# Graph layer with typed-edge attention, relational mean messages and gated output

A Trainium2 kernel in raw Bass, and a series of changes to it. Each change is traced through the code, then its result is given.

The kernel runs one program per engine inside a single Block and orders them only with semaphores. SP streams 72 weight pieces through the `SLOTS` ring in `raw`: `raw_landed` tells TensorE that a piece is there, and `piece_used` tells SP that its slot is free. TensorE turns tiles, multiplies the pieces into `acc`, and uses `turn` and `side` for edge keys, codes, scores, mixed values and message sums. VectorE forms the layer norm, one-hot edges, softmax sums and bias additions, ScalarE copies PSUM out and evaluates exponentials and tanh, and GpSimd builds constants and the edge mask. Several early buffers, such as `row_i`, `row_h` and `rel_hot`, borrow bytes of tensors that are filled much later.

## The inputs

The reference program's inputs, by name, type and shape:

~~~text
x: float32 [96, 1024]
src: int32 [1632]
dst: int32 [1632]
edge_type_5: int32 [1632]
edge_type_8: int32 [1632]
L0_gnn_edge_type_weights: float32 [4]
L0_gnn_wq: float32 [1024, 1024]
L0_gnn_bq: float32 [1024]
L0_gnn_wk: float32 [1024, 1024]
L0_gnn_bk: float32 [1024]
L0_gnn_wv: float32 [1024, 1024]
L0_gnn_bv: float32 [1024]
L0_gnn_wiq: float32 [1024, 1024]
L0_gnn_biq: float32 [1024]
L0_gnn_wik: float32 [1024, 1024]
L0_gnn_bik: float32 [1024]
L0_gnn_wiv: float32 [1024, 1024]
L0_gnn_biv: float32 [1024]
L0_gnn_wo: float32 [1024, 1024]
L0_gnn_bo: float32 [1024]
L1_gnn_weight: float32 [8, 1024, 1024]
L1_gnn_root: float32 [1024, 1024]
L1_gnn_bias: float32 [1024]
L1_gnn_w_gate: float32 [2048, 1024]
L1_gnn_b_gate: float32 [1024]
~~~

## The kernel

This version passes the check below. Parts that the changes do not touch are left out, as marked.

~~~python
from contextlib import ExitStack
import numpy as np
import concourse.bass as bass
from concourse import mybir
F32 = mybir.dt.float32
F32R = mybir.dt.float32r
F16 = mybir.dt.float16
I32 = mybir.dt.int32
ALU = mybir.AluOpType
ACT = mybir.ActivationFunctionType
AX = mybir.AxisListType
P = 128
LN_EPS = 1e-5
NO_EDGE = -1e30
WQ, WK, WIQ, WIK, WV, WIV, WO, ROOT, REL0 = range(9)
RELATIONS = 8
WG_X, WG_U = REL0 + RELATIONS, REL0 + RELATIONS + 1
PIECES = 4
SEQUENCE = [WQ, WK, WIQ, WIK, WV, WIV, WO, ROOT, WG_X, *range(REL0, REL0 + RELATIONS), WG_U]
KINDS = [0, 2, 1, 3]
KINDS_WIV = [0, 1, 2, 3]
SLOTS = 10
PACK = 2048
def kind_of(n):
    return (KINDS_WIV if SEQUENCE[n // PIECES] == WIV else KINDS)[n % PIECES]
def transfers(n):
    if n == 0:
        return [slice(0, P)]
    return [slice(j, P, 4) for j in range(4)]
def landed(n):
    return 16 * sum(len(transfers(i)) for i in range(n % SLOTS, n + 1, SLOTS))
B_Q, B_K, B_IQ, B_IK, B_V, B_IV, B_O, B_U, B_Z = range(9)
TAKEN = [WQ, WK, WIQ, WIK, WV, WIV, WO, REL0 + RELATIONS - 1]
def gnn_kernel(nc, x, weights, biases, edge_columns, edge_rows, type_weights, out):
    N, D = x.shape
    C = D // P
    HALF = D // 2
    CH = C // 2
    R = RELATIONS
    HEADS = 16
    HD = D // HEADS
    HH = HEADS // 2
    HQ = HH // 2
    EP = edge_columns.shape[0]
    EC = edge_columns.shape[1] // 4
    E = EP * EC
    BANK_CHUNKS = EC // 4
    SCALE = float(HD) ** -0.5
    N_PIECES = PIECES * len(SEQUENCE)
    TW = N * CH
    NB = biases.shape[0]
# ... lines 52 to 54 left out
    with ExitStack() as ctx:
        def sb(name, shape, dt=F32):
            return ctx.enter_context(nc.sbuf_tensor(name, shape, dt))
        def sem(name):
            return ctx.enter_context(nc.semaphore(name))
# ... lines 60 to 90 left out
        bias_cols = sb("bias_cols", [P, NB * C])
        ident = sb("ident", [P, P])
        ones = sb("ones", [P, P], F32R)
        pow_args = sb("pow_args", [N, 2])
        stats = sb("stats", [N, 2, 6])
        ones_f = sb("ones_f", [N, P])
        moments = sb("moments", [N, 4])
        row_max = sb("row_max", [N, HEADS])
        row_sum = sb("row_sum", [N, HEADS])
        row_inv = sb("row_inv", [N, HEADS])
        edge_i = sb("edge_i", [EP, 4 * EC], I32)
        edge_f = sb("edge_f", [EP, 4 * EC])
        edge_tmp = sb("edge_tmp", [EP, 8 * EC])
        key_mul = sb("key_mul", [2, EP], F16)
        node_iota = sb("node_iota", [EP, TW], F16)
        src_hot = sb("src_hot", [EP, EC, N], F16)
        dst_hot = sb("dst_hot", [EP, EC, N], F16)
        base_i = sb("base_i", [EP, EC], I32)
        tw_in = sb("tw_in", [N, 4])
        tw = sb("tw", [N, 16])
        mask = sb("mask", [N, N])
        mask_t = sb("mask_t", [N, 4, N])
        code_i = sb("code_i", [N, N], I32)
        code_f = sb("code_f", [N, N])
        code_m = sb("code_m", [N, 2, N])
        row_i = mean[0:2, :, :].rearrange("p c n -> p (c n)").bitcast(I32)[:, 0:E]
        row_h = out_rows[0:2, :].bitcast(F16)[:, 0:E]
        iota_i = per_count[0:EP, 0:TW].bitcast(I32)
        same_key = v2[0:EP, :].bitcast(F16)[:, 0:EC * EP].rearrange("p (c e) -> p c e", e=EP)
        rel_hot = mean[0:EP, :, :].rearrange("p c n -> p (c n)").bitcast(F16)[:, 0:EC * TW]\
            .rearrange("p (e n) -> p e n", n=TW)
        acc = [ctx.enter_context(nc.psum_tensor(f"acc{i}", [P, 2, HALF], F32)) for i in range(2)]
        turn = ctx.enter_context(nc.psum_tensor("turn", [P, 2, HALF], F32))
        side = ctx.enter_context(nc.psum_tensor("side", [P, 2, HALF], F32))
# ... lines 125 to 133 left out
        vec = sem("vec")
        pool = sem("pool")
        x_turned = sem("x_turned")
        x_biased = sem("x_biased")
        bias_turned = sem("bias_turned")
        bias_ready = sem("bias_ready")
        moments_ready = sem("moments_ready")
        scale_ready = sem("scale_ready")
        diag_ready = sem("diag_ready")
        scale_shown = sem("scale_shown")
        scale_taken = sem("scale_taken")
        h_scaled = sem("h_scaled")
        normed = sem("normed")
        h_turned = sem("h_turned")
        h_ready = sem("h_ready")
        taken = sem("taken")
        edges_ready = sem("edges_ready")
        row_ready = sem("row_ready")
        iota_made = sem("iota_made")
        iota_ready = sem("iota_ready")
        keys_shown = sem("keys_shown")
        keys_compared = sem("keys_compared")
        same_masked = sem("same_masked")
        dup_found = sem("dup_found")
        code_ready = sem("code_ready")
# ... lines 159 to 214 left out
        def edges(k):
            return edge_f[:, k * EC:(k + 1) * EC]
# ... lines 217 to 219 left out
        def first_piece(m):
            return PIECES * SEQUENCE.index(m)
        def done_at(m, b):
            return first_piece(m) + (2 + 2 * b if m == WIV else 3 + b)
        def taken_at(m, b):
            return 2 * TAKEN.index(m) + b + 1
        def bank(t, b):
            return t[:, b, 0:TW]
        def half(t, b):
            return t[:, b * TW:(b + 1) * TW]
        def cols(t, b):
            return t[:, b * HALF:(b + 1) * HALF]
        def fourth(t, q):
            return t[:, q * D // 4:(q + 1) * D // 4]
        def h_turn(q):
            return (turn, acc[1])[q // 2][:, q % 2, 0:2 * N]
        def by_chunk(ap):
            return ap.rearrange("p (c n) -> p c n", n=N)
        def bias_of(m, b):
            at = m * C + b * CH
            return bias_cols[:, at:at + CH].rearrange("p (c a) -> p c a", a=1).to_broadcast([P, CH, N])
        block = ctx.enter_context(nc.Block())
        @block.sync
        def _(sp):
            def fetch(n):
                where = PIECES * SEQUENCE[n // PIECES] + kind_of(n)
                if n >= SLOTS:
                    sp.wait_ge(piece_used, n - SLOTS + 1)
                for part in transfers(n):
                    sp.dma_start(raw[part, n % SLOTS, :], weights[where, part]).then_inc(raw_landed[n % SLOTS], 16)
            sp.dma_start(cols(x_sb, 0), cols(x, 0)).then_inc(x_landed[0], 16)
            for n in range(N_PIECES):
                fetch(n)
            sp.wait_ge(out_first, 2)
            sp.dma_start(cols(out, 0), cols(out_rows, 0)).then_inc(out_landed, 16)
            sp.wait_ge(out_last, 1)
            sp.dma_start(out[:, D - P:D], out_rows[:, D - P:D]).then_inc(out_landed, 16)
            sp.wait_ge(out_landed, 48)
        @block.gpsimd
        def _(gp):
            own = [0]
            def step(ins):
                own[0] += 1
                ins.then_inc(pool, 1)
                gp.wait_ge(pool, own[0])
            step(gp.memset(ident[:, :], 0.0))
            gp.affine_select(out=ident[:, :], in_=ident[:, :], compare_op=ALU.not_equal, fill=1.0, base=0,
                             pattern=[[-1, P]], channel_multiplier=1).then_inc(consts_ready, 1)
            gp.memset(ones[:, :].bitcast(F32), 1.0).then_inc(consts_ready, 1)
            gp.memset(ones_f[:, :], 1.0).then_inc(consts_ready, 1)
            gp.memset(inv_width[:, :], 1.0 / D).then_inc(consts_ready, 1)
            gp.memset(pow_args[:, 0:1], LN_EPS).then_inc(consts_ready, 1)
            gp.memset(pow_args[:, 1:2], -0.5).then_inc(consts_ready, 1)
            gp.iota(iota_i, [[1, TW]], base=0, channel_multiplier=0).then_inc(iota_made, 1)
            gp.wait_ge(consts_ready, 6)
            def inverse_root():
                gp.tensor_tensor(moments[:, 3:4], moments[:, 2:3], pow_args[:, 1:2],
                                 ALU.pow).then_inc(scale_ready, 1)
            gp.wait_ge(moments_ready, 1)
            step(gp.tensor_tensor(moments[:, 2:3], moments[:, 1:2], pow_args[:, 0:1], ALU.add))
            inverse_root()
            step(gp.memset(key_mul[:, :], 1.0))
            gp.memset(key_mul[0:1, :], float(N)).then_inc(edges_ready, 1)
            gp.wait_ge(edges_landed, 16)
            step(gp.tensor_copy(edge_f[:, :], edge_i[:, :]))
            step(gp.tensor_scalar(zero_f, src_f, float(N), None, ALU.mult))
            gp.tensor_tensor(key_f, zero_f, dst_f, ALU.add).then_inc(edges_ready, 1)
            step(gp.tensor_scalar(upper_f, type8_f, float(R // 2), float(R // 2), ALU.is_ge, ALU.mult))
            gp.tensor_scalar(rel_step_f, upper_f, (PACK - 1) / (R // 2), 1.0, ALU.mult, ALU.add).then_inc(edges_ready, 1)
            step(gp.tensor_tensor(dup_f, type8_f, upper_f, ALU.subtract))
            step(gp.tensor_scalar(dup_f, dup_f, float(N), None, ALU.mult))
            gp.tensor_tensor(rel_key_f, dup_f, dst_f, ALU.add).then_inc(edges_ready, 1)
            step(gp.tensor_scalar(zero_f, type5_f, 0.0, 4.0, ALU.is_equal, ALU.mult))
            step(gp.tensor_tensor(code_e, type5_f, zero_f, ALU.add))
# ... lines 294 to 297 left out
            gp.affine_select(out=same_key[:, :, :], in_=same_key[:, :, :], compare_op=ALU.is_gt, fill=0.0,
                             base=0, pattern=[[0, EC], [1, EP]], channel_multiplier=-1).then_inc(same_masked, 1)
            gp.wait_ge(dup_found, 1)
            step(gp.tensor_scalar(zero_f, dup_f, 0.0, None, ALU.is_equal))
            gp.tensor_tensor(code_e, code_e, zero_f, ALU.mult).then_inc(code_ready, 1)
            gp.wait_ge(code_decoded, 1)
            gp.wait_ge(type_w_ready, 1)
            step(gp.tensor_scalar(code_m[:, 0, :], code_f[:, :], 0.0, 4.0, ALU.is_equal, ALU.mult))
            step(gp.tensor_tensor(code_m[:, 1, :], code_m[:, 0, :], ident[0:N, 0:N], ALU.mult))
            step(gp.tensor_tensor(code_m[:, 0, :], code_f[:, :], code_m[:, 1, :], ALU.add))
            gp.tensor_scalar(mask[:, :], code_m[:, 0, :], 0.0, NO_EDGE, ALU.is_equal, ALU.mult).then_inc(pool, 1)
            for k in range(4):
                gp.tensor_scalar(mask_t[:, k, :], code_m[:, 0, :], float(k + 1), tw[:, 12 + k:13 + k],
                                 ALU.is_equal, ALU.mult).then_inc(pool, 1)
            own[0] += 5
            gp.wait_ge(pool, own[0])
            for k in range(3):
                step(gp.tensor_tensor(mask[:, :], mask[:, :], mask_t[:, k, :], ALU.add))
            gp.tensor_tensor(mask[:, :], mask[:, :], mask_t[:, 3, :], ALU.add).then_inc(mask_ready, 1)
            gp.wait_ge(var_ready, 1)
            inverse_root()
            gp.wait_ge(per_count_ready, 4)
            for c in range(C):
                gp.wait_ge(sums_taken, c + 1)
                gp.tensor_tensor(mean[:, c, TW:2 * TW], mean[:, c, TW:2 * TW], half(per_count, 1),
                                 ALU.mult).then_inc(mean_later, 1)
        @block.scalar
        def _(act):
            act.dma_start(cols(x_sb, 1), cols(x, 1)).then_inc(x_landed[1], 16)
            act.dma_start(bias_rows[:, :], biases.rearrange("m (c p) -> (m c) p", p=P)).then_inc(bias_landed, 16)
            act.dma_start(row_i, edge_rows).then_inc(rows_landed, 16)
            act.dma_start(edge_i[:, :], edge_columns).then_inc(edges_landed, 16)
            act.dma_start(tw_in[:, :], type_weights.to_broadcast([N, 4])).then_inc(types_landed, 16)
            act.wait_ge(bias_turned, 1)
            act.activation(bias_cols[:, :], acc[1][:, 1, 0:NB * C], ACT.Copy).then_inc(bias_ready, 1)
            for q in range(4):
                act.wait_ge(h_turned, q + 1)
                act.activation(rT[:, 2 * q * N:2 * (q + 1) * N], h_turn(q), ACT.Copy).then_inc(h_ready, 1)
            act.wait_ge(rows_landed, 16)
            act.activation(row_h, row_i, ACT.Copy).then_inc(row_ready, 1)
            act.wait_ge(iota_made, 1)
            act.activation(node_iota[:, :], iota_i, ACT.Copy).then_inc(iota_ready, 1)
            act.wait_ge(types_landed, 16)
            act.activation(tw[:, 0:4], tw_in[:, :], ACT.Abs).then_inc(soft, 1)
            act.activation(tw[:, 8:12], tw_in[:, :], ACT.Relu).then_inc(soft, 1)
# ... lines 343 to 346 left out
            def exponentials(h):
                act.wait_ge(shifted, h + 1)
                span = attn[:, h * HH * N:(h + 1) * HH * N]
                act.activation(span, span, ACT.Exp).then_inc(exp_ready, 1)
            def take_v2(b):
                act.wait_ge(v2_turned, b + 1)
                act.activation(cols(v2, b)[0:N, :], acc[0][0:N, b, :], ACT.Copy).then_inc(v2_ready, 1)
            def take_mix(b):
                act.wait_ge(mixed, b + 1)
                act.activation(half(hT, b), bank(turn, b), ACT.Copy).then_inc(mix_ready, 1)
            exponentials(0)
            exponentials(1)
# ... lines 359 to 367 left out
            act.wait_ge(counts_split, 1)
            act.activation(half(counts, 0), packed_low[:, :], ACT.Copy).then_inc(counts_taken, 1)
            act.wait_ge(counts_split, 2)
            act.activation(half(counts, 1), packed_high[:, :], ACT.Copy, scale=1.0 / PACK).then_inc(counts_taken, 1)
            act.wait_ge(totals_shown, 1)
            act.activation(per_count[:, :].rearrange("p (b n) -> p b n", b=2), side[:, :, 0:TW],
                           ACT.Copy).then_inc(totals_taken, 1)
            for b in range(2):
                act.wait_ge(rows_turned, b + 1)
                act.activation(cols(msgs[0], b), turn[0:N, b, :], ACT.Copy).then_inc(msgs_high, 1)
            for c in range(C):
                act.wait_ge(sums_shown, 2 * c + 2)
                act.activation(mean[:, c, TW:2 * TW], bank((turn, side)[c % 2], 1), ACT.Copy).then_inc(sums_taken, 1)
            for b in range(2):
                act.wait_ge(taken, taken_at(TAKEN[-1], b))
                act.activation(half(gateT, b), half(uT, b), ACT.Tanh).then_inc(tanh_ready, 1)
            act.wait_ge(out_turned, 1)
            act.activation(fourth(out_rows, 0), turn[0:N, 0, 0:D // 4], ACT.Copy).then_inc(out_first, 1)
            act.wait_ge(out_turned, 2)
            act.activation(out_rows[:, HALF:D - P], turn[0:N, 1, 0:3 * P], ACT.Copy).then_inc(out_ready, 1)
            act.wait_ge(out_ready, 1)
            act.dma_start(out[:, HALF:D - P], out_rows[:, HALF:D - P]).then_inc(out_landed, 16)
            act.wait_ge(out_landed, 48)
        @block.vector
        def _(dve):
            own = [0]
            def step(ins):
                own[0] += 1
                ins.then_inc(vec, 1)
                dve.wait_ge(vec, own[0])
            def take(m, b, dst, bias):
                dve.wait_ge(piece_used, done_at(m, b))
                a = acc[1 if SEQUENCE.index(m) % 2 or m >= ROOT else 0]
                dve.tensor_tensor(by_chunk(half(dst, b)), by_chunk(bank(a, b)), bias_of(bias, b),
                                  ALU.add).then_inc(taken, 1)
            def take_both(m, dst, bias):
                for b in range(2):
                    take(m, b, dst, bias)
            def aggregate():
                own[0] += 2
                dve.wait_ge(vec, own[0])
                return dve.bn_aggr(moments[:, 0:2], stats[:, :, :])
            for b in range(2):
                dve.wait_ge(x_landed[b], 16)
                dve.bn_stats(stats[:, b, :], cols(x_sb, b)).then_inc(vec, 1)
            aggregate().then_inc(moments_ready, 1)
            dve.wait_ge(moments_ready, 1)
            for q in range(4):
                dve.tensor_scalar(fourth(rows, q), fourth(x_sb, q), moments[:, 0:1], 0.0,
                                  ALU.subtract, ALU.max).then_inc(normed, 1)
            dve.wait_ge(scale_ready, 1)
            dve.tensor_scalar(scale_diag[:, :], ident[0:N, 0:N], moments[:, 3:4], None,
                              ALU.mult).then_inc(diag_ready, 1)
            dve.wait_ge(bias_ready, 1)
            for b in range(2):
                dve.wait_ge(x_turned, b + 1)
                dve.tensor_tensor(by_chunk(half(xT, b)), by_chunk(bank(side, b)), bias_of(B_O, b),
                                  ALU.add).then_inc(x_biased, 1)
            def compare_keys(r):
                dve.wait_ge(keys_shown, r + 1)
                if r == 0:
                    dve.wait_ge(edges_ready, 2)
                shown = (turn, side)[r]
                for b in range(2):
                    c = (2 * r + b) * BANK_CHUNKS
                    key = key_f[:, c:c + BANK_CHUNKS].rearrange("p (c a) -> p c a", a=1)
                    dve.tensor_tensor(same_key[:, c:c + BANK_CHUNKS, :],
                                      shown[0:EP, b, 0:BANK_CHUNKS * EP].rearrange("p (c e) -> p c e", e=EP),
                                      key.to_broadcast([EP, BANK_CHUNKS, EP]),
                                      ALU.is_equal).then_inc(keys_compared, 1)
            def one_hot(dst, node, done):
                dve.tensor_tensor(dst[:, :, :],
                                  node_iota[:, 0:N].rearrange("p (a n) -> p a n", a=1).to_broadcast([EP, EC, N]),
                                  node.rearrange("p (c a) -> p c a", a=1).to_broadcast([EP, EC, N]),
                                  ALU.is_equal).then_inc(done, 1)
# ... lines 443 to 449 left out
            for b in range(2):
                dve.tensor_tensor(by_chunk(half(hT, b)), by_chunk(half(rT, b)), scale_of_chunks,
                                  ALU.mult).then_inc(h_scaled, 1)
            def take_scaled(m, b, dst, bias):
                dve.wait_ge(piece_used, done_at(m, b))
                step(dve.tensor_tensor(by_chunk(half(dst, b)), by_chunk(bank(acc[0], b)), scale_of_chunks, ALU.mult))
                dve.tensor_tensor(by_chunk(half(dst, b)), by_chunk(half(dst, b)), bias_of(bias, b),
                                  ALU.add).then_inc(taken, 1)
            dve.wait_ge(iota_ready, 1)
            one_hot(src_hot, src_f, src_hot_ready)
            one_hot(dst_hot, dst_f, dst_equal)
            take_scaled(WQ, 0, qT, B_Q)
            dve.wait_ge(same_masked, 1)
            dve.tensor_reduce(dup_f, same_key[:, :, :], AX.X, ALU.max).then_inc(dup_found, 1)
            take_scaled(WQ, 1, qT, B_Q)
            dve.wait_ge(code_ready, 1)
# ... lines 466 to 470 left out
            def take_codes(r):
                dve.wait_ge(codes_shown, r + 1)
                dve.tensor_reduce(code_m[:, r, :],
                                  (side, turn)[r][0:N, :, 0:TW].rearrange("p b (c d) -> p d b c", d=N), AX.XY,
                                  ALU.max).then_inc(codes_taken, 1)
            def rel_one_hot(c):
                dve.tensor_scalar(rel_hot[:, c, :], node_iota[:, :], rel_key_f[:, c:c + 1], rel_step_f[:, c:c + 1],
                                  ALU.is_equal, ALU.mult).then_inc(rel_hot_ready, 1)
# ... lines 479 to 493 left out
            def head_rows(h):
                return attn[:, h * HH * N:(h + 1) * HH * N].rearrange("p (j m) -> p j m", m=N)
            def spread(t, h):
                return t[:, h * HH:(h + 1) * HH].rearrange("p (j a) -> p j a", a=1).to_broadcast([N, HH, N])
# ... lines 498 to 512 left out
            def divide_by_sums(h):
                dve.wait_ge(exp_ready, h + 1)
                span = slice(h * HH, (h + 1) * HH)
                step(dve.tensor_reduce(row_sum[:, span], head_rows(h), AX.X, ALU.add))
                dve.reciprocal(row_inv[:, span], row_sum[:, span]).then_inc(inv_ready, 1)
                dve.wait_ge(inv_ready, h + 1)
                dve.tensor_tensor(head_rows(h), head_rows(h), spread(row_inv, h), ALU.mult).then_inc(probs_ready, 1)
# ... lines 520 to 526 left out
            def squares(t, i, j):
                return t[32 * i:32 * (i + 1), :].rearrange("p (j m) -> p j m", m=N)[:, :, 32 * j:32 * (j + 1)]
# ... lines 529 to 535 left out
            def sum_chunks(to, src, done):
                dve.tensor_reduce(chunk_sum[:, to, :], src.rearrange("p (c n) -> p n c", n=N), AX.X,
                                  ALU.add).then_inc(done, 1)
            sum_chunks(0, xT, vec)
            own[0] += 1
            for b in range(2):
                dve.wait_ge(piece_used, done_at(WO, b))
                if b == 0:
                    sum_chunks(1, bank(acc[0], b), vec)
                    own[0] += 1
                    dve.wait_ge(vec, own[0])
                    dve.tensor_tensor(chunk_sum[:, 0, :], chunk_sum[:, 0, :], chunk_sum[:, 1, :],
                                      ALU.add).then_inc(chunks_summed, 1)
                else:
                    sum_chunks(2, bank(acc[0], b), chunks_summed)
                dve.tensor_tensor(half(xT, b), bank(acc[0], b), half(xT, b), ALU.add).then_inc(taken, 1)
            dve.wait_ge(taken, taken_at(WO, 1))
            dve.wait_ge(mean_shown, 1)
# ... lines 554 to 564 left out
            dve.wait_ge(var_shown, 1)
            dve.tensor_scalar(moments[:, 2:3], turn[0:N, 1, 0:1], LN_EPS, None, ALU.add).then_inc(var_ready, 1)
            dve.wait_ge(scale_ready, 2)
            dve.tensor_scalar(x1_diag[:, :], ident[0:N, 0:N], moments[:, 3:4], None,
                              ALU.mult).then_inc(x1_diag_ready, 1)
            dve.wait_ge(x1_scale_shown, 1)
            step(dve.tensor_copy(x1_scale[:, :], turn[:, 1, 0:N]))
            x1_scales = x1_scale[:, :].rearrange("p (a n) -> p a n", a=1).to_broadcast([P, CH, N])
            dve.wait_ge(r_ready, 2)
            for b in range(2):
                dve.tensor_tensor(by_chunk(half(h2T, b)), by_chunk(half(hT, b)), x1_scales,
                                  ALU.mult).then_inc(h2_ready, 1)
            dve.wait_ge(totals_taken, 1)
            step(dve.tensor_scalar(per_count[:, :], per_count[:, :], 1.0, None, ALU.max))
            def invert_counts(q):
                span = per_count[:, q * 2 * N:(q + 1) * 2 * N]
                dve.reciprocal(span, span).then_inc(per_count_ready, 1)
            def take_root(b):
                dve.wait_ge(piece_used, done_at(ROOT, b))
                step(dve.tensor_tensor(by_chunk(half(uT, b)), by_chunk(bank(acc[1], b)), x1_scales, ALU.mult))
                dve.tensor_tensor(by_chunk(half(uT, b)), by_chunk(half(uT, b)), bias_of(B_U, b),
                                  ALU.add).then_inc(root_taken, 1)
            invert_counts(0)
            for b in range(2):
                dve.wait_ge(msgs_high, b + 1)
                dve.tensor_tensor(cols(msgs[1], b), turn[0:N, b, :], cols(msgs[0], b).bitcast(F32),
                                  ALU.subtract).then_inc(msgs_low, 1)
            take_root(0)
            invert_counts(1)
            take_root(1)
            dve.wait_ge(per_count_ready, 2)
            def take_sums(c):
                dve.wait_ge(sums_shown, 2 * c + 1)
                dve.tensor_tensor(mean[:, c, 0:TW], bank((turn, side)[c % 2], 0), half(per_count, 0),
                                  ALU.mult).then_inc(mean_ready, 1)
            for c in range(C):
                take_sums(c)
            invert_counts(2)
            invert_counts(3)
            for b in range(2):
                dve.wait_ge(piece_used, done_at(WG_X, b))
                dve.tensor_tensor(by_chunk(half(outT, b)), by_chunk(bank(acc[0], b)), bias_of(B_Z, b),
                                  ALU.add).then_inc(z_taken, 1)
            for b in range(2):
                dve.tensor_tensor(half(baseT, b), half(xT, b), half(h2T, b), ALU.add).then_inc(vec, 1)
            own[0] += 2
            dve.wait_ge(root_taken, 2)
            for b in range(2):
                dve.wait_ge(piece_used, done_at(TAKEN[-1], b))
                dve.tensor_tensor(half(uT, b), bank(acc[1], b), half(uT, b), ALU.add).then_inc(taken, 1)
            dve.wait_ge(z_taken, 2)
            for b in range(2):
# ... lines 617 to 620 left out
            def make_out(z, first, chunks):
                span = slice(first * N, (first + chunks) * N)
                step(dve.tensor_tensor(outT[:, span], z, gateT[:, span], ALU.mult))
                dve.tensor_tensor(outT[:, span], outT[:, span], baseT[:, span], ALU.add).then_inc(out_made, 1)
            dve.wait_ge(piece_used, done_at(WG_U, 0))
            make_out(bank(acc[0], 0), 0, CH)
            dve.wait_ge(z_shown, 1)
# ... lines 628 to 632 left out
            dve.wait_ge(out_turned, 1)
            dve.tensor_copy(fourth(out_rows, 1), acc[1][0:N, 1, 0:D // 4]).then_inc(out_first, 1)
            dve.wait_ge(out_turned, 3)
            dve.tensor_copy(out_rows[:, D - P:D], acc[1][0:N, 0, 0:P]).then_inc(out_last, 1)
        @block.tensor
        def _(pe):
            def piece(n, moving, a, opens=True, closes=True):
                s, kind = n % SLOTS, kind_of(n)
                b, k0 = kind // 2, CH * (kind % 2)
                pe.wait_ge(raw_landed[s], landed(n))
                for c in range(CH):
                    for k in range(CH):
                        for g in range(2):
                            at = k * HALF + c * P + g * HD
                            mm = pe.matmul(a[g * HD:(g + 1) * HD, b, c * N:(c + 1) * N], raw[:, s, at:at + HD],
                                           moving(k0 + k), start=opens and k0 == 0 and c == 0 and k == 0,
                                           stop=closes and k0 > 0 and c == CH - 1 and k == CH - 1)
                mm.then_inc(piece_used, 1)
            def of(t):
                return lambda k: t[:, k * N:(k + 1) * N]
            def turn_rows(dst, b, src, done):
                for c in range(CH):
                    t = pe.transpose(dst[:, b, c * N:(c + 1) * N],
                                     src[:, (b * CH + c) * P:(b * CH + c + 1) * P], ident[0:N, 0:N])
                t.then_inc(done, 1)
            def turn_columns(dst, b, src, done):
                for c in range(CH):
                    t = pe.transpose(dst[0:N, b, c * P:(c + 1) * P],
                                     src[:, (b * CH + c) * N:(b * CH + c + 1) * N], ident[:, :])
                t.then_inc(done, 1)
            def show_keys(r):
                if r == 0:
                    pe.wait_ge(edges_ready, 1)
                    pe.wait_ge(row_ready, 1)
                else:
                    pe.wait_ge(x_biased, 2)
                w = BANK_CHUNKS * EP
                for b in range(2):
                    mm = pe.matmul((turn, side)[r][0:EP, b, 0:w], key_mul[:, :],
                                   row_h[:, (2 * r + b) * w:(2 * r + b + 1) * w], start=True, stop=True)
                mm.then_inc(keys_shown, 1)
            def show_codes(r):
                if r == 0:
                    pe.wait_ge(keys_compared, 4)
                    pe.wait_ge(src_hot_ready, 1)
                    pe.wait_ge(dst_hot_ready, 1)
                for j in range(EC // 2):
                    c = r * EC // 2 + j
                    mm = pe.matmul((side, turn)[r][0:N, j // CH, (j % CH) * N:(j % CH + 1) * N], src_hot[:, c, :],
                                   dst_hot[:, c, :], start=True, stop=True)
                mm.then_inc(codes_shown, 1)
            def count(c):
                if c == 0:
                    pe.wait_ge(rel_hot_ready, EC)
                pe.matmul(side[0:N, 0, 0:TW], src_hot[:, c, :], rel_hot[:, c, :], start=c == 0,
                          stop=c == EC - 1).then_inc(counted, 1)
            def show_scores(h):
                pe.wait_ge(taken, taken_at(WIK, h))
                if h == 0:
                    pe.wait_ge(codes_taken, 2)
                for j in range(HQ):
                    for odd in range(2):
                        rows_ = slice(odd * HD, (odd + 1) * HD)
                        at = slice((h * HQ + j) * N, (h * HQ + j + 1) * N)
                        mm = pe.matmul((side, turn)[h][0:N, odd, j * N:(j + 1) * N], q2T[rows_, at], k2T[rows_, at],
                                       start=True, stop=True)
                mm.then_inc(scores_shown, 1)
            def turn_v2(b):
                pe.wait_ge(taken, taken_at(WIV, b))
                turn_columns(acc[0], b, kT, v2_turned)
            def mix_values(h):
# ... lines 704 to 707 left out
                for j in range(HQ):
                    for odd in range(2):
                        head = h * HH + 2 * j + odd
                        at = (h * HH + odd * HQ + j) * N
                        mm = pe.matmul(turn[odd * HD:(odd + 1) * HD, h, j * N:(j + 1) * N],
                                       v2[0:N, head * HD:(head + 1) * HD], attnT[:, at:at + N],
                                       start=True, stop=True)
                mm.then_inc(mixed, 1)
            pe.wait_ge(consts_ready, 1)
            for b in range(2):
                pe.wait_ge(x_landed[b], 16)
                turn_rows(side, b, x_sb, x_turned)
            pe.wait_ge(bias_landed, 16)
            pe.transpose(acc[1][:, 1, 0:NB * C], bias_rows[:, :], ident[0:NB * C, 0:NB * C]).then_inc(bias_turned, 1)
            for q in range(4):
                pe.wait_ge(normed, q + 1)
                if q == 3:
                    pe.wait_ge(bias_ready, 1)
                for c in range(2):
                    t = pe.transpose(h_turn(q)[:, c * N:(c + 1) * N], rows[:, (2 * q + c) * P:(2 * q + c + 1) * P],
                                     ident[0:N, 0:N])
                t.then_inc(h_turned, 1)
            n = first_piece(WQ)
            pe.wait_ge(h_ready, 2)
            piece(n, of(rT), acc[0])
            show_keys(0)
            show_keys(1)
            pe.wait_ge(diag_ready, 1)
            pe.wait_ge(h_ready, 4)
            pe.matmul(acc[1][:, 0, 0:N], ones_f[:, :], scale_diag[:, :], start=True, stop=True).then_inc(scale_shown, 1)
            piece(n + 1, of(rT), acc[0])
            piece(n + 2, of(rT), acc[0])
# ... lines 740 to 786 left out
            piece(n + 3, of(hT), acc[0])
            def average(to, part, first, last):
                for g in range(2):
                    mm = pe.matmul(to[g * HD:(g + 1) * HD, :], inv_width[:, :], chunk_sum[:, part, :], start=first,
                                   stop=last)
                return mm
# ... lines 793 to 796 left out
            pe.wait_ge(chunks_summed, 2)
            average(turn[:, 0, 0:N], 2, False, True).then_inc(mean_shown, 1)
            for c in range(3, EC):
                count(c)
            def sum_messages(c):
                if c == 0:
                    pe.wait_ge(msgs_low, 2)
                    pe.wait_ge(counts_taken, 2)
                elif c == 1:
                    pe.wait_ge(totals_taken, 1)
                for s in range(2):
                    for b in range(2):
                        if c >= 2 and s == 0:
                            pe.wait_ge((mean_ready, sums_taken)[b], c - 1)
                        mm = pe.matmul(bank((turn, side)[c % 2], b), msgs[s][:, c * P:(c + 1) * P], half(counts, b),
                                       start=s == 0, stop=s == 1)
                        if s == 1:
                            mm.then_inc(sums_shown, 1)
            n = first_piece(ROOT)
            pe.wait_ge(r_ready, 1)
            piece(n, of(hT), acc[1])
            pe.wait_ge(squares_summed, 1)
            pe.matmul(turn[0:N, 1, 0:1], chunk_sum[:, 3, :], inv_width[:, 0:1], start=True,
                      stop=True).then_inc(var_shown, 1)
            piece(n + 1, of(hT), acc[1])
            pe.wait_ge(x1_diag_ready, 1)
            pe.matmul(turn[:, 1, 0:N], ones_f[:, :], x1_diag[:, :], start=True, stop=True).then_inc(x1_scale_shown, 1)
            pe.wait_ge(counts_taken, 2)
            for b in range(2):
                mm = pe.matmul(bank(side, b), ones[0:N, :], half(counts, b), start=True, stop=True)
            mm.then_inc(totals_shown, 1)
            pe.wait_ge(r_ready, 2)
            piece(n + 2, of(hT), acc[1])
            for b in range(2):
                pe.wait_ge(h2_ready, b + 1)
                turn_columns(turn, b, h2T, rows_turned)
            piece(n + 3, of(hT), acc[1])
            n = first_piece(WG_X)
            for j in range(PIECES):
                piece(n + j, of(h2T), acc[0])
                if j == 1:
                    for c in range(C):
                        sum_messages(c)
            def of_mean(r):
                return lambda k: mean[:, k, r * N:(r + 1) * N]
            for r in range(R):
                n = first_piece(REL0 + r)
                for j in range(PIECES):
                    if r == 0 and j < 2:
                        pe.wait_ge(root_taken, j + 1)
                    if r == 0 and j % 2 == 0:
                        pe.wait_ge(mean_ready, CH if j == 0 else C)
                    if r == R // 2 and j % 2 == 0:
                        pe.wait_ge(mean_later, CH if j == 0 else C)
                    piece(n + j, of_mean(r), acc[1], opens=r == 0, closes=r == R - 1)
            def gate_piece(n):
                s, kind = n % SLOTS, kind_of(n)
                b, k0 = kind // 2, CH * (kind % 2)
                pe.wait_ge(raw_landed[s], landed(n))
                for c in range(CH):
                    alone = b == 1 and c >= 2
# ... lines 858 to 864 left out
                    if b == 1 and k0 > 0 and c > 0:
                        mm.then_inc(z_shown, 1)
                if not (b == 1 and k0 > 0):
                    mm.then_inc(piece_used, 1)
            n = first_piece(WG_U)
            for j in range(PIECES):
# ... lines 871 to 886 left out
def kernel(**inputs):
# ... lines 888 to 891 left out
    D = gate.shape[1]
# ... lines 893 to 898 left out
    E = a["src"].shape[0]
# ... lines 900 to 912 left out
    args = [nc.dram_tensor(k, v.shape, mybir.dt.from_np(v.dtype), kind="ExternalInput").ap()
            for k, v in arrays.items()]
    out = nc.dram_tensor("out", a["x"].shape, F32, kind="ExternalOutput").ap()
# ... lines 916 to 919 left out
~~~

## The check

Each version is built for the chip and then run in the instruction-level simulator with its race detector on. The run must end, and the outputs must be finite and agree with the reference within bounds. A version can fail by a data race (a PSUM bank conflict among them), a semaphore race, a deadlock, NaN or inf, wrong values, a read of memory that it has not written, or a refusal by the build. The simulator fills memory that was never written with NaN and refuses most reads of bytes that still belong to an earlier tile.

## Change 1, to the kernel above

~~~diff
--- before.py
+++ after.py
@@ -19,16 +19,14 @@
 SEQUENCE = [WQ, WK, WIQ, WIK, WV, WIV, WO, ROOT, WG_X, *range(REL0, REL0 + RELATIONS), WG_U]
 KINDS = [0, 2, 1, 3]
 KINDS_WIV = [0, 1, 2, 3]
-SLOTS = 10
+SLOTS = 6
 PACK = 2048
 def kind_of(n):
     return (KINDS_WIV if SEQUENCE[n // PIECES] == WIV else KINDS)[n % PIECES]
 def transfers(n):
-    if n == 0:
-        return [slice(0, P)]
-    return [slice(j, P, 4) for j in range(4)]
+    return 1 if n < 4 else 2
 def landed(n):
-    return 16 * sum(len(transfers(i)) for i in range(n % SLOTS, n + 1, SLOTS))
+    return 16 * sum(transfers(i) for i in range(n % SLOTS, n + 1, SLOTS))
 B_Q, B_K, B_IQ, B_IK, B_V, B_IV, B_O, B_U, B_Z = range(9)
 TAKEN = [WQ, WK, WIQ, WIK, WV, WIV, WO, REL0 + RELATIONS - 1]
 def gnn_kernel(nc, x, weights, biases, edge_columns, edge_rows, type_weights, out):
@@ -94,7 +92,8 @@
         pow_args = sb("pow_args", [N, 2])
         stats = sb("stats", [N, 2, 6])
         ones_f = sb("ones_f", [N, P])
-        moments = sb("moments", [N, 4])
+        moments = sb("moments", [N, 6])
+        x_sums = sb("x_sums", [N, 2])
         row_max = sb("row_max", [N, HEADS])
         row_sum = sb("row_sum", [N, HEADS])
         row_inv = sb("row_inv", [N, HEADS])
@@ -137,6 +136,8 @@
         x_biased = sem("x_biased")
         bias_turned = sem("bias_turned")
         bias_ready = sem("bias_ready")
+        first_landed = sem("first_landed")
+        x_summed = sem("x_summed")
         moments_ready = sem("moments_ready")
         scale_ready = sem("scale_ready")
         diag_ready = sem("diag_ready")
@@ -238,6 +239,7 @@
         def bias_of(m, b):
             at = m * C + b * CH
             return bias_cols[:, at:at + CH].rearrange("p (c a) -> p c a", a=1).to_broadcast([P, CH, N])
+        first_kind = PIECES * SEQUENCE[0] + kind_of(0)
         block = ctx.enter_context(nc.Block())
         @block.sync
         def _(sp):
@@ -245,10 +247,15 @@
                 where = PIECES * SEQUENCE[n // PIECES] + kind_of(n)
                 if n >= SLOTS:
                     sp.wait_ge(piece_used, n - SLOTS + 1)
-                for part in transfers(n):
+                for j in range(transfers(n)):
+                    part = slice(j, P, transfers(n))
                     sp.dma_start(raw[part, n % SLOTS, :], weights[where, part]).then_inc(raw_landed[n % SLOTS], 16)
-            sp.dma_start(cols(x_sb, 0), cols(x, 0)).then_inc(x_landed[0], 16)
-            for n in range(N_PIECES):
+            for b in range(2):
+                sp.dma_start(cols(x_sb, b), cols(x, b)).then_inc(x_landed[b], 16)
+            early = CH * HALF // 2
+            sp.dma_start(raw[:, 0, 0:early], weights[first_kind][:, 0:early]).then_inc(first_landed, 16)
+            sp.dma_start(raw[:, 0, early:2 * early], weights[first_kind][:, early:2 * early]).then_inc(raw_landed[0], 16)
+            for n in range(1, N_PIECES):
                 fetch(n)
             sp.wait_ge(out_first, 2)
             sp.dma_start(cols(out, 0), cols(out_rows, 0)).then_inc(out_landed, 16)
@@ -276,7 +283,7 @@
                 gp.tensor_tensor(moments[:, 3:4], moments[:, 2:3], pow_args[:, 1:2],
                                  ALU.pow).then_inc(scale_ready, 1)
             gp.wait_ge(moments_ready, 1)
-            step(gp.tensor_tensor(moments[:, 2:3], moments[:, 1:2], pow_args[:, 0:1], ALU.add))
+            step(gp.tensor_tensor(moments[:, 2:3], moments[:, 5:6], pow_args[:, 0:1], ALU.add))
             inverse_root()
             step(gp.memset(key_mul[:, :], 1.0))
             gp.memset(key_mul[0:1, :], float(N)).then_inc(edges_ready, 1)
@@ -323,11 +330,12 @@
                                  ALU.mult).then_inc(mean_later, 1)
         @block.scalar
         def _(act):
-            act.dma_start(cols(x_sb, 1), cols(x, 1)).then_inc(x_landed[1], 16)
             act.dma_start(bias_rows[:, :], biases.rearrange("m (c p) -> (m c) p", p=P)).then_inc(bias_landed, 16)
             act.dma_start(row_i, edge_rows).then_inc(rows_landed, 16)
             act.dma_start(edge_i[:, :], edge_columns).then_inc(edges_landed, 16)
             act.dma_start(tw_in[:, :], type_weights.to_broadcast([N, 4])).then_inc(types_landed, 16)
+            act.wait_ge(x_landed[1], 16)
+            act.activation(attn[:, 0:HALF], cols(x_sb, 1), ACT.Copy, accum_out=x_sums[:, 1:2]).then_inc(x_summed, 1)
             act.wait_ge(bias_turned, 1)
             act.activation(bias_cols[:, :], acc[1][:, 1, 0:NB * C], ACT.Copy).then_inc(bias_ready, 1)
             for q in range(4):
@@ -403,18 +411,19 @@
             def take_both(m, dst, bias):
                 for b in range(2):
                     take(m, b, dst, bias)
-            def aggregate():
-                own[0] += 2
-                dve.wait_ge(vec, own[0])
-                return dve.bn_aggr(moments[:, 0:2], stats[:, :, :])
-            for b in range(2):
-                dve.wait_ge(x_landed[b], 16)
-                dve.bn_stats(stats[:, b, :], cols(x_sb, b)).then_inc(vec, 1)
-            aggregate().then_inc(moments_ready, 1)
-            dve.wait_ge(moments_ready, 1)
+            dve.wait_ge(x_landed[0], 16)
+            step(dve.tensor_reduce(x_sums[:, 0:1], cols(x_sb, 0), AX.X, ALU.add))
+            dve.wait_ge(x_summed, 1)
+            step(dve.tensor_scalar(moments[:, 0:1], x_sums[:, 0:1], x_sums[:, 1:2], 1.0 / D, ALU.add, ALU.mult))
             for q in range(4):
                 dve.tensor_scalar(fourth(rows, q), fourth(x_sb, q), moments[:, 0:1], 0.0,
                                   ALU.subtract, ALU.max).then_inc(normed, 1)
+            dve.wait_ge(x_landed[1], 16)
+            for b in range(2):
+                dve.bn_stats(stats[:, b, :], cols(x_sb, b)).then_inc(vec, 1)
+            own[0] += 2
+            dve.wait_ge(vec, own[0])
+            dve.bn_aggr(moments[:, 4:6], stats[:, :, :]).then_inc(moments_ready, 1)
             dve.wait_ge(scale_ready, 1)
             dve.tensor_scalar(scale_diag[:, :], ident[0:N, 0:N], moments[:, 3:4], None,
                               ALU.mult).then_inc(diag_ready, 1)
@@ -729,7 +738,16 @@
                 t.then_inc(h_turned, 1)
             n = first_piece(WQ)
             pe.wait_ge(h_ready, 2)
-            piece(n, of(rT), acc[0])
+            pe.wait_ge(first_landed, 16)
+            for k in range(CH):
+                if k == CH // 2:
+                    pe.wait_ge(raw_landed[0], landed(0))
+                for c in range(CH):
+                    for g in range(2):
+                        at = k * HALF + c * P + g * HD
+                        mm = pe.matmul(acc[0][g * HD:(g + 1) * HD, 0, c * N:(c + 1) * N], raw[:, 0, at:at + HD],
+                                       of(rT)(k), start=k == 0 and c == 0, stop=False)
+            mm.then_inc(piece_used, 1)
             show_keys(0)
             show_keys(1)
             pe.wait_ge(diag_ready, 1)
~~~

This change cuts `SLOTS` to six, uses fewer transfers for every piece after the first, splits the first weight piece across `first_landed` and `raw_landed[0]`, and forms the mean from `x_sums` while `bn_stats` runs later. Two things are to be checked: whether `x_summed` orders both `x_sums` and the landed `x_sb` before `rows` is computed, and whether the k-outer first piece reads only landed bytes and keeps every partial sum in `acc[0]`.

ACT issues the Copy of `cols(x_sb, 1)` behind `act.wait_ge(x_landed[1], 16)`; that same instruction writes `x_sums[:, 1:2]` and raises `x_summed`. VectorE waits for `x_landed[0]`, reduces the other half under `step`, waits for `x_summed`, and forms `moments[:, 0:1]` under a second `step`. The four `rows` instructions follow, so both sums are complete and both halves of `x_sb` have landed. `bn_aggr` later fills columns 4 and 5, and GpSimd reads the variance at `moments[:, 5:6]`, so column 0 is left alone.

The copy of `3 * P` columns into `HALF:D - P` makes D 1024 and `early` 1024. For k = 0 and 1 the last read ends at 512 + 384 + 64 + 64 = 1024, inside `first_landed`; k = 2 and 3 follow `landed(0)` = 16. `start` is set only at k = 0, c = 0, once per 64-partition half, before that half's other columns are written. The Trainium skill's PSUM page says this clears bits, not data, so every other c overwrites at k = 0 and adds afterwards. No partial sum is lost. With six slots, `fetch(n)` waits for `piece_used` ≥ n - 5, so piece n - 6 has been read, and `landed` adds up the same `transfers` that `fetch` issues.

Verdict: it passes the check.

Result: the version passed the check.

## Change 2, to the kernel above

~~~diff
--- before.py
+++ after.py
@@ -101,7 +101,8 @@
         edge_i = sb("edge_i", [EP, 4 * EC], I32)
         edge_f = sb("edge_f", [EP, 4 * EC])
         edge_tmp = sb("edge_tmp", [EP, 8 * EC])
-        key_mul = sb("key_mul", [2, EP], F16)
+        KEY_ROWS = 3 * 32 + 2
+        key_mul = sb("key_mul", [KEY_ROWS, EP], F16)
         node_iota = sb("node_iota", [EP, TW], F16)
         src_hot = sb("src_hot", [EP, EC, N], F16)
         dst_hot = sb("dst_hot", [EP, EC, N], F16)
@@ -113,8 +114,8 @@
         code_i = sb("code_i", [N, N], I32)
         code_f = sb("code_f", [N, N])
         code_m = sb("code_m", [N, 2, N])
-        row_i = mean[0:2, :, :].rearrange("p c n -> p (c n)").bitcast(I32)[:, 0:E]
-        row_h = out_rows[0:2, :].bitcast(F16)[:, 0:E]
+        row_i = mean[0:KEY_ROWS, :, :].rearrange("p c n -> p (c n)").bitcast(I32)[:, 0:E // 4]
+        row_h = gateT[0:KEY_ROWS, :].bitcast(F16)[:, 0:E // 4]
         iota_i = per_count[0:EP, 0:TW].bitcast(I32)
         same_key = v2[0:EP, :].bitcast(F16)[:, 0:EC * EP].rearrange("p (c e) -> p c e", e=EP)
         rel_hot = mean[0:EP, :, :].rearrange("p c n -> p (c n)").bitcast(F16)[:, 0:EC * TW]\
@@ -149,6 +150,7 @@
         taken = sem("taken")
         edges_ready = sem("edges_ready")
         row_ready = sem("row_ready")
+        rows_cleared = sem("rows_cleared")
         iota_made = sem("iota_made")
         iota_ready = sem("iota_ready")
         keys_shown = sem("keys_shown")
@@ -262,6 +264,7 @@
                 own[0] += 1
                 ins.then_inc(pool, 1)
                 gp.wait_ge(pool, own[0])
+            gp.memset(row_i, 0).then_inc(rows_cleared, 1)
             step(gp.memset(ident[:, :], 0.0))
             gp.affine_select(out=ident[:, :], in_=ident[:, :], compare_op=ALU.not_equal, fill=1.0, base=0,
                              pattern=[[-1, P]], channel_multiplier=1).then_inc(consts_ready, 1)
@@ -279,6 +282,8 @@
             step(gp.tensor_tensor(moments[:, 2:3], moments[:, 1:2], pow_args[:, 0:1], ALU.add))
             inverse_root()
             step(gp.memset(key_mul[:, :], 1.0))
+            for q in range(1, 4):
+                step(gp.memset(key_mul[32 * q:32 * q + 1, :], float(N)))
             gp.memset(key_mul[0:1, :], float(N)).then_inc(edges_ready, 1)
             gp.wait_ge(edges_landed, 16)
             step(gp.tensor_copy(edge_f[:, :], edge_i[:, :]))
@@ -325,15 +330,18 @@
         def _(act):
             act.dma_start(cols(x_sb, 1), cols(x, 1)).then_inc(x_landed[1], 16)
             act.dma_start(bias_rows[:, :], biases.rearrange("m (c p) -> (m c) p", p=P)).then_inc(bias_landed, 16)
-            act.dma_start(row_i, edge_rows).then_inc(rows_landed, 16)
             act.dma_start(edge_i[:, :], edge_columns).then_inc(edges_landed, 16)
+            act.wait_ge(rows_cleared, 1)
+            for k in range(2):
+                act.dma_start(row_i[k:KEY_ROWS:32, :],
+                              edge_rows[k:k + 1, :].rearrange("a (q e) -> (a q) e", q=4)).then_inc(rows_landed, 16)
             act.dma_start(tw_in[:, :], type_weights.to_broadcast([N, 4])).then_inc(types_landed, 16)
             act.wait_ge(bias_turned, 1)
             act.activation(bias_cols[:, :], acc[1][:, 1, 0:NB * C], ACT.Copy).then_inc(bias_ready, 1)
             for q in range(4):
                 act.wait_ge(h_turned, q + 1)
                 act.activation(rT[:, 2 * q * N:2 * (q + 1) * N], h_turn(q), ACT.Copy).then_inc(h_ready, 1)
-            act.wait_ge(rows_landed, 16)
+            act.wait_ge(rows_landed, 32)
             act.activation(row_h, row_i, ACT.Copy).then_inc(row_ready, 1)
             act.wait_ge(iota_made, 1)
             act.activation(node_iota[:, :], iota_i, ACT.Copy).then_inc(iota_ready, 1)
@@ -666,10 +674,10 @@
                     pe.wait_ge(row_ready, 1)
                 else:
                     pe.wait_ge(x_biased, 2)
-                w = BANK_CHUNKS * EP
                 for b in range(2):
-                    mm = pe.matmul((turn, side)[r][0:EP, b, 0:w], key_mul[:, :],
-                                   row_h[:, (2 * r + b) * w:(2 * r + b + 1) * w], start=True, stop=True)
+                    at = 32 * (2 * r + b)
+                    mm = pe.matmul((turn, side)[r][0:EP, b, 0:BANK_CHUNKS * EP], key_mul[at:at + 2, :],
+                                   row_h[at:at + 2, :], start=True, stop=True)
                 mm.then_inc(keys_shown, 1)
             def show_codes(r):
                 if r == 0:
~~~

This change spreads the edge key rows over four 32-partition groups, clearing `row_i` first, loading it with two strided transfers, moving `row_h` into `gateT`, and slicing `key_mul` to match. Two things are to be checked: whether each matmul in `show_keys` pairs the right two rows of `key_mul` and `row_h` at a legal start partition, and whether `row_i` and `row_h` have their bytes in `mean` and `gateT` to themselves while in use.

`row_i[k:KEY_ROWS:32, :]` names partitions k, 32 + k, 64 + k and 96 + k, and the source is row k of `edge_rows` cut into four runs of E // 4. Partition 32q + k therefore holds quarter q of row k. GpSimd sets all of `key_mul` to 1.0, then rows 32, 64 and 96 to N under `step`, then row 0, whose increment is the `edges_ready` that PE awaits. Each matmul takes rows `at` and `at + 1` of both operands with `at` = 0, 32, 64 or 96, the legal starts on the Trainium skill's TensorE page. The four row tiles write four different banks.

The memset of `row_i` precedes both transfers through `rows_cleared`, and ACT's copy waits for 2 × 16 = 32, so no unwritten row is read. `mean` is next used by `rel_one_hot`, defined below `dve.wait_ge(code_ready, 1)`. That count follows the reduction of `same_key`, which `compare_keys` fills behind `keys_shown`, and PE had waited for `row_ready`. The tanh into `gateT` waits for the last relation's pieces, issued on PE long after `show_keys`. Both regions are free when reused.

Verdict: it passes the check.

Result: the version passed the check.

## Change 3, on top of change 2

~~~diff
--- before.py
+++ after.py
@@ -247,7 +247,11 @@
                 where = PIECES * SEQUENCE[n // PIECES] + kind_of(n)
                 if n >= SLOTS:
                     sp.wait_ge(piece_used, n - SLOTS + 1)
-                for part in transfers(n):
+                for j, part in enumerate(transfers(n)):
+                    if n >= 3 and j == 0:
+                        sp.wait_ge(raw_landed[(n - 2) % SLOTS], landed(n - 2))
+                    elif n >= 3:
+                        sp.wait_ge(raw_landed[(n - 1) % SLOTS], landed(n - 1) - 16 * (4 - j))
                     sp.dma_start(raw[part, n % SLOTS, :], weights[where, part]).then_inc(raw_landed[n % SLOTS], 16)
             sp.dma_start(cols(x_sb, 0), cols(x, 0)).then_inc(x_landed[0], 16)
             for n in range(N_PIECES):
@@ -330,17 +334,17 @@
         def _(act):
             act.dma_start(cols(x_sb, 1), cols(x, 1)).then_inc(x_landed[1], 16)
             act.dma_start(bias_rows[:, :], biases.rearrange("m (c p) -> (m c) p", p=P)).then_inc(bias_landed, 16)
-            act.dma_start(edge_i[:, :], edge_columns).then_inc(edges_landed, 16)
             act.wait_ge(rows_cleared, 1)
             for k in range(2):
                 act.dma_start(row_i[k:KEY_ROWS:32, :],
                               edge_rows[k:k + 1, :].rearrange("a (q e) -> (a q) e", q=4)).then_inc(rows_landed, 16)
+            act.dma_start(edge_i[:, :], edge_columns).then_inc(edges_landed, 16)
             act.dma_start(tw_in[:, :], type_weights.to_broadcast([N, 4])).then_inc(types_landed, 16)
-            act.wait_ge(bias_turned, 1)
-            act.activation(bias_cols[:, :], acc[1][:, 1, 0:NB * C], ACT.Copy).then_inc(bias_ready, 1)
             for q in range(4):
                 act.wait_ge(h_turned, q + 1)
                 act.activation(rT[:, 2 * q * N:2 * (q + 1) * N], h_turn(q), ACT.Copy).then_inc(h_ready, 1)
+            act.wait_ge(bias_turned, 1)
+            act.activation(bias_cols[:, :], side[:, 1, TW:TW + NB * C], ACT.Copy).then_inc(bias_ready, 1)
             act.wait_ge(rows_landed, 32)
             act.activation(row_h, row_i, ACT.Copy).then_inc(row_ready, 1)
             act.wait_ge(iota_made, 1)
@@ -380,9 +384,9 @@
             act.wait_ge(totals_shown, 1)
             act.activation(per_count[:, :].rearrange("p (b n) -> p b n", b=2), side[:, :, 0:TW],
                            ACT.Copy).then_inc(totals_taken, 1)
-            for b in range(2):
-                act.wait_ge(rows_turned, b + 1)
-                act.activation(cols(msgs[0], b), turn[0:N, b, :], ACT.Copy).then_inc(msgs_high, 1)
+            act.wait_ge(rows_turned, (P // 32) * (N // 32))
+            for b in range(2):
+                act.activation(cols(msgs[0], b), cols(rows, b), ACT.Copy).then_inc(msgs_high, 1)
             for c in range(C):
                 act.wait_ge(sums_shown, 2 * c + 2)
                 act.activation(mean[:, c, TW:2 * TW], bank((turn, side)[c % 2], 1), ACT.Copy).then_inc(sums_taken, 1)
@@ -582,6 +586,12 @@
             for b in range(2):
                 dve.tensor_tensor(by_chunk(half(h2T, b)), by_chunk(half(hT, b)), x1_scales,
                                   ALU.mult).then_inc(h2_ready, 1)
+            dve.wait_ge(h2_ready, 2)
+            for i in range(P // 32):
+                for j in range(N // 32):
+                    dve.transpose(
+                        rows[32 * j:32 * (j + 1), :].rearrange("p (c f) -> p c f", f=P)[:, :, 32 * i:32 * (i + 1)],
+                        by_chunk(h2T[32 * i:32 * (i + 1), :])[:, :, 32 * j:32 * (j + 1)]).then_inc(rows_turned, 1)
             dve.wait_ge(totals_taken, 1)
             step(dve.tensor_scalar(per_count[:, :], per_count[:, :], 1.0, None, ALU.max))
             def invert_counts(q):
@@ -595,7 +605,7 @@
             invert_counts(0)
             for b in range(2):
                 dve.wait_ge(msgs_high, b + 1)
-                dve.tensor_tensor(cols(msgs[1], b), turn[0:N, b, :], cols(msgs[0], b).bitcast(F32),
+                dve.tensor_tensor(cols(msgs[1], b), cols(rows, b), cols(msgs[0], b).bitcast(F32),
                                   ALU.subtract).then_inc(msgs_low, 1)
             take_root(0)
             invert_counts(1)
@@ -725,16 +735,15 @@
             for b in range(2):
                 pe.wait_ge(x_landed[b], 16)
                 turn_rows(side, b, x_sb, x_turned)
-            pe.wait_ge(bias_landed, 16)
-            pe.transpose(acc[1][:, 1, 0:NB * C], bias_rows[:, :], ident[0:NB * C, 0:NB * C]).then_inc(bias_turned, 1)
             for q in range(4):
                 pe.wait_ge(normed, q + 1)
-                if q == 3:
-                    pe.wait_ge(bias_ready, 1)
                 for c in range(2):
                     t = pe.transpose(h_turn(q)[:, c * N:(c + 1) * N], rows[:, (2 * q + c) * P:(2 * q + c + 1) * P],
                                      ident[0:N, 0:N])
                 t.then_inc(h_turned, 1)
+            pe.wait_ge(bias_landed, 16)
+            pe.transpose(side[:, 1, TW:TW + NB * C], bias_rows[:, :],
+                         ident[0:NB * C, 0:NB * C]).then_inc(bias_turned, 1)
             n = first_piece(WQ)
             pe.wait_ge(h_ready, 2)
             piece(n, of(rT), acc[0])
@@ -835,14 +844,12 @@
             mm.then_inc(totals_shown, 1)
             pe.wait_ge(r_ready, 2)
             piece(n + 2, of(hT), acc[1])
-            for b in range(2):
-                pe.wait_ge(h2_ready, b + 1)
-                turn_columns(turn, b, h2T, rows_turned)
             piece(n + 3, of(hT), acc[1])
             n = first_piece(WG_X)
+            pe.wait_ge(h2_ready, 2)
             for j in range(PIECES):
                 piece(n + j, of(h2T), acc[0])
-                if j == 1:
+                if j == 2:
                     for c in range(C):
                         sum_messages(c)
             def of_mean(r):
~~~

This change paces weight transfers with waits on `raw_landed`, moves the bias transpose into `side`, and builds the message rows with `dve.transpose` into `rows`. Two things are to be checked: whether every wait for `landed(n - 1) - 16 * (4 - j)` names a count that the transfers then in flight make definite, and whether the blocks in `rows` are complete and correctly placed when `rows_turned` releases their reader.

With `SLOTS` = 10, pieces 0, 1 and 2 are issued without pacing, and piece 2 puts four transfers on `raw_landed[2]`, each adding 16. In `fetch(3)`, j = 0 waits for `landed(1)` = 64 on `raw_landed[1]`, which needs all four transfers of piece 1. Then j = 1 waits on `raw_landed[2]` for 64 - 16 * 3 = 16 while all four transfers of piece 2 may be in flight.

The Trainium skill's DMA page says a transfer's increments come from engines that finish independently, and that transfers sharing a semaphore can fill each other's count. So 16 can be supplied by any of the four and does not mean that the first has landed. This wait is the first indefinite one; j = 2 and 3 repeat it with 32 and 48. The waits only pace: `piece_used` guards slots and PE awaits the full `landed(n)`, so a chip would read no wrong byte; only the check's semaphore rule breaks.

The `rows` blocks raise `rows_turned` 4 × (N // 32) times, exactly ACT's wait. That place holds, but the indefinite pacing wait remains a semaphore race.

Verdict: it fails with a semaphore race.

Result: the version failed with a semaphore race.

~~~text
SemaphoreRace: SP (I-65) waits for semaphore $108 raw_landed2 >= 16, which can be met by SP (I-58) (incremented it to 16) and also by SP (I-61) (incremented it to 64): on hardware the wait may pass after either.
~~~

## Change 4, on top of change 2

~~~diff
--- before.py
+++ after.py
@@ -247,6 +247,8 @@
                 where = PIECES * SEQUENCE[n // PIECES] + kind_of(n)
                 if n >= SLOTS:
                     sp.wait_ge(piece_used, n - SLOTS + 1)
+                if n >= 3:
+                    sp.wait_ge(raw_landed[(n - 2) % SLOTS], landed(n - 2))
                 for part in transfers(n):
                     sp.dma_start(raw[part, n % SLOTS, :], weights[where, part]).then_inc(raw_landed[n % SLOTS], 16)
             sp.dma_start(cols(x_sb, 0), cols(x, 0)).then_inc(x_landed[0], 16)
@@ -330,17 +332,17 @@
         def _(act):
             act.dma_start(cols(x_sb, 1), cols(x, 1)).then_inc(x_landed[1], 16)
             act.dma_start(bias_rows[:, :], biases.rearrange("m (c p) -> (m c) p", p=P)).then_inc(bias_landed, 16)
-            act.dma_start(edge_i[:, :], edge_columns).then_inc(edges_landed, 16)
             act.wait_ge(rows_cleared, 1)
             for k in range(2):
                 act.dma_start(row_i[k:KEY_ROWS:32, :],
                               edge_rows[k:k + 1, :].rearrange("a (q e) -> (a q) e", q=4)).then_inc(rows_landed, 16)
+            act.dma_start(edge_i[:, :], edge_columns).then_inc(edges_landed, 16)
             act.dma_start(tw_in[:, :], type_weights.to_broadcast([N, 4])).then_inc(types_landed, 16)
-            act.wait_ge(bias_turned, 1)
-            act.activation(bias_cols[:, :], acc[1][:, 1, 0:NB * C], ACT.Copy).then_inc(bias_ready, 1)
             for q in range(4):
                 act.wait_ge(h_turned, q + 1)
                 act.activation(rT[:, 2 * q * N:2 * (q + 1) * N], h_turn(q), ACT.Copy).then_inc(h_ready, 1)
+            act.wait_ge(bias_turned, 1)
+            act.activation(bias_cols[:, :], side[:, 1, TW:TW + NB * C], ACT.Copy).then_inc(bias_ready, 1)
             act.wait_ge(rows_landed, 32)
             act.activation(row_h, row_i, ACT.Copy).then_inc(row_ready, 1)
             act.wait_ge(iota_made, 1)
@@ -380,9 +382,9 @@
             act.wait_ge(totals_shown, 1)
             act.activation(per_count[:, :].rearrange("p (b n) -> p b n", b=2), side[:, :, 0:TW],
                            ACT.Copy).then_inc(totals_taken, 1)
-            for b in range(2):
-                act.wait_ge(rows_turned, b + 1)
-                act.activation(cols(msgs[0], b), turn[0:N, b, :], ACT.Copy).then_inc(msgs_high, 1)
+            act.wait_ge(rows_turned, (P // 32) * (N // 32))
+            for b in range(2):
+                act.activation(cols(msgs[0], b), cols(rows, b), ACT.Copy).then_inc(msgs_high, 1)
             for c in range(C):
                 act.wait_ge(sums_shown, 2 * c + 2)
                 act.activation(mean[:, c, TW:2 * TW], bank((turn, side)[c % 2], 1), ACT.Copy).then_inc(sums_taken, 1)
@@ -582,6 +584,12 @@
             for b in range(2):
                 dve.tensor_tensor(by_chunk(half(h2T, b)), by_chunk(half(hT, b)), x1_scales,
                                   ALU.mult).then_inc(h2_ready, 1)
+            dve.wait_ge(h2_ready, 2)
+            for i in range(P // 32):
+                for j in range(N // 32):
+                    dve.transpose(
+                        rows[32 * j:32 * (j + 1), :].rearrange("p (c f) -> p c f", f=P)[:, :, 32 * i:32 * (i + 1)],
+                        by_chunk(h2T[32 * i:32 * (i + 1), :])[:, :, 32 * j:32 * (j + 1)]).then_inc(rows_turned, 1)
             dve.wait_ge(totals_taken, 1)
             step(dve.tensor_scalar(per_count[:, :], per_count[:, :], 1.0, None, ALU.max))
             def invert_counts(q):
@@ -595,7 +603,7 @@
             invert_counts(0)
             for b in range(2):
                 dve.wait_ge(msgs_high, b + 1)
-                dve.tensor_tensor(cols(msgs[1], b), turn[0:N, b, :], cols(msgs[0], b).bitcast(F32),
+                dve.tensor_tensor(cols(msgs[1], b), cols(rows, b), cols(msgs[0], b).bitcast(F32),
                                   ALU.subtract).then_inc(msgs_low, 1)
             take_root(0)
             invert_counts(1)
@@ -725,16 +733,15 @@
             for b in range(2):
                 pe.wait_ge(x_landed[b], 16)
                 turn_rows(side, b, x_sb, x_turned)
-            pe.wait_ge(bias_landed, 16)
-            pe.transpose(acc[1][:, 1, 0:NB * C], bias_rows[:, :], ident[0:NB * C, 0:NB * C]).then_inc(bias_turned, 1)
             for q in range(4):
                 pe.wait_ge(normed, q + 1)
-                if q == 3:
-                    pe.wait_ge(bias_ready, 1)
                 for c in range(2):
                     t = pe.transpose(h_turn(q)[:, c * N:(c + 1) * N], rows[:, (2 * q + c) * P:(2 * q + c + 1) * P],
                                      ident[0:N, 0:N])
                 t.then_inc(h_turned, 1)
+            pe.wait_ge(bias_landed, 16)
+            pe.transpose(side[:, 1, TW:TW + NB * C], bias_rows[:, :],
+                         ident[0:NB * C, 0:NB * C]).then_inc(bias_turned, 1)
             n = first_piece(WQ)
             pe.wait_ge(h_ready, 2)
             piece(n, of(rT), acc[0])
@@ -835,14 +842,12 @@
             mm.then_inc(totals_shown, 1)
             pe.wait_ge(r_ready, 2)
             piece(n + 2, of(hT), acc[1])
-            for b in range(2):
-                pe.wait_ge(h2_ready, b + 1)
-                turn_columns(turn, b, h2T, rows_turned)
             piece(n + 3, of(hT), acc[1])
             n = first_piece(WG_X)
+            pe.wait_ge(h2_ready, 2)
             for j in range(PIECES):
                 piece(n + j, of(h2T), acc[0])
-                if j == 1:
+                if j == 2:
                     for c in range(C):
                         sum_messages(c)
             def of_mean(r):
~~~

This change makes each fetch from the fourth on wait for the piece two before it, moves the bias transpose into `side`, and replaces the message turn with `dve.transpose` into `rows`. Two things are to be checked: whether the bias columns and the turned `x` share `side` bank 1 without loss or simultaneous access, and whether the `rows` blocks match `h2T` transposed and are ordered by `rows_turned` before `msgs` is made.

PE turns `x_sb` into columns 0 to `TW` of each `side` bank and afterwards writes the bias into bank 1 from `TW` on. The columns are disjoint, and a turn's clear touches written-bits, not data. ACT reads bank 1 behind `bias_turned`; VectorE reads `side` only after `bias_ready`; PE writes `side` again in `show_keys(1)` behind `x_biased` = 2. Each engine thus has the bank alone in turn. `h_turn(3)` keeps `acc[1]` bank 1, which the bias no longer uses.

Block (i, j) puts `h2T[32i + b, c, 32j + a]` at row 32j + a, column c * P + 32i + b of `rows`, for all eight chunks. With i over 4 and j over N // 32, every feature and node is covered. `dve.wait_ge(h2_ready, 2)` completes the source. The earlier readers of `rows` are PE turns issued before the matmul behind `x1_scale_shown`, and PE matmuls complete in program order. ACT waits for 4 × (N // 32) increments, the whole set, and VectorE's second read follows `msgs_high`.

The fetch wait asks for the full `landed(n - 2)`; that slot's next increments belong to piece n + 8, issued later. The count is definite.

Verdict: it passes the check.

Result: the version passed the check.

## Change 5, on top of change 4

~~~diff
--- before.py
+++ after.py
@@ -247,8 +247,6 @@
                 where = PIECES * SEQUENCE[n // PIECES] + kind_of(n)
                 if n >= SLOTS:
                     sp.wait_ge(piece_used, n - SLOTS + 1)
-                if n >= 3:
-                    sp.wait_ge(raw_landed[(n - 2) % SLOTS], landed(n - 2))
                 for part in transfers(n):
                     sp.dma_start(raw[part, n % SLOTS, :], weights[where, part]).then_inc(raw_landed[n % SLOTS], 16)
             sp.dma_start(cols(x_sb, 0), cols(x, 0)).then_inc(x_landed[0], 16)
~~~

This change removes the wait in `fetch` on `raw_landed[(n - 2) % SLOTS]`, so weight transfers are held back only by `piece_used`. Two things are to be checked: whether `piece_used` alone keeps each slot of `raw` from being overwritten before its last matmul has read it, and whether each `raw_landed` count reaches `landed(n)` only when all transfers of that piece have landed.

`SLOTS` is 10, so `fetch(n)` with n ≥ 10 waits for `piece_used` ≥ n - 9. `piece` adds one per piece, on its last matmul, and PE matmuls complete in program order, so that count means piece n - 10 has finished reading. Piece n - 10 is the previous occupant of slot n % 10. The largest such wait is 71 - 9 = 62, reached before the `WG_U` pieces, which start at index 68. Every overwrite therefore follows the last read of its slot.

`raw_landed[s]` receives 16 per transfer: 64 per piece, and only 16 for piece 0. Hence slot 0 gives 16, 80, 144 and so on, and every other slot gives multiples of 64, which are the sums in `landed(n)`. Piece n + 10 on the same semaphore cannot be issued until `piece_used` reaches n + 1, after PE has passed its wait for piece n. At that wait the issued transfers add up to exactly `landed(n)`, so reaching it needs every engine's increment of every one. The strides `slice(j, P, 4)` for j = 0 to 3 cover all 128 partitions, so the whole slot has landed, in whatever order its transfers finish.

Verdict: it passes the check.

Result: the version passed the check.
